# A change to a kernel

A Trainium2 kernel in raw Bass. Each change is traced through the code before it is run; then its result is given, and at the end why.

## The inputs

The reference program's inputs, by name, type and shape:

~~~text
x: float32 [6250, 128]
src: int32 [106250]
dst: int32 [106250]
edge_attr_64: float32 [106250, 64]
L0_gnn_W1: float32 [3, 128, 256]
L0_gnn_b1: float32 [3, 256]
L0_gnn_gamma: float32 [3, 256]
L0_gnn_beta: float32 [3, 256]
L0_gnn_W2: float32 [3, 256, 128]
L0_gnn_b2: float32 [3, 128]
L1_gnn_nw0: float32 [64, 128]
L1_gnn_ew0: float32 [64, 64]
L1_gnn_fnw0: float32 [128, 128]
L1_gnn_fnb0: float32 [128]
L1_gnn_few0: float32 [128, 128]
L1_gnn_feb0: float32 [128]
L1_gnn_g0: float32 [128]
L1_gnn_b0: float32 [128]
L1_gnn_nw1: float32 [64, 128]
L1_gnn_ew1: float32 [64, 128]
L1_gnn_fnw1: float32 [128, 128]
L1_gnn_fnb1: float32 [128]
L1_gnn_few1: float32 [128, 128]
L1_gnn_feb1: float32 [128]
L1_gnn_g1: float32 [128]
L1_gnn_b1: float32 [128]
L1_gnn_nw2: float32 [64, 128]
L1_gnn_ew2: float32 [64, 128]
L1_gnn_fnw2: float32 [128, 128]
L1_gnn_fnb2: float32 [128]
L1_gnn_few2: float32 [128, 128]
L1_gnn_feb2: float32 [128]
L1_gnn_g2: float32 [128]
L1_gnn_b2: float32 [128]
~~~

## The kernel

This version passes the check below. Parts that the changes do not touch are left out, as marked.

~~~python
from contextlib import ExitStack
import concourse.bass as bass
from concourse import mybir
F32, I32, BF16 = mybir.dt.float32, mybir.dt.int32, mybir.dt.bfloat16
U8, F8 = mybir.dt.uint8, mybir.dt.float8e4
F32R = mybir.dt.float32r
ALU = mybir.AluOpType
ACT = mybir.ActivationFunctionType
AX = mybir.AxisListType.X
N, E, D, DE, HID, HALF = 6250, 106250, 128, 64, 256, 64
ROW = D + HALF
L = 3
P = 128
TILE = 125
SPLIT = TILE // 16 * 16
CH = 250
NCH = N // CH
J = 4
GE = P * J
NG = -(-E // GE)
LAST = E - (NG - 1) * GE
W = P // 3
WW = 2 * W
NP = N + WW
GT = NG // 2
RING = 8
NPAIR, SLOTS = NG // 2, RING // 2
EPS_MSG, EPS = 1e-7, 1e-5
TINY = 1e-37
RANGE = 60.0
HC = 31 * RING
BEHIND = 3 * RING
# ... lines 33 to 61 stand in the diff
    return FIRST_STEP + before // STEP_COLUMNS
def slot_of(i):
    return (i if i < WHOLE else i - WHOLE - 1) % SLOTS3
def landed(layer, i):
    slot = slot_of(i)
# ... lines 67 to 69 left out
def dense_jobs():
    jobs = [(pairs_of(c) + 3, c * CH, pairs_of(c), True) for c in range(CUT // CH)]
    chunks = 0
    for r, (at, widths) in enumerate(REGIONS):
        for width in widths:
# ... lines 75 to 79 left out
    for ready, node, least, sparse in sorted(jobs):
        now = max(now + 1, ready)
        out.append((now, node, least, sparse))
# ... lines 83 to 91 stand in the diff
class At:
    def __init__(self, base, off):
# ... lines 94 to 111 left out
def wait(e, sem, i, m=1, c=None):
# ... lines 113 to 115 left out
def gnn_kernel(nc, a, out):
    with ExitStack() as ctx:
        def sb(name, shape, dt=F32):
            return ctx.enter_context(nc.sbuf_tensor(name, shape, dt))
        def sem(name):
            return ctx.enter_context(nc.semaphore(name))
# ... lines 122 to 125 left out
        adjacency = dram("adjacency", [(len(REGIONS) + 1) * SPAN * PITCH, 1], U8)
# ... lines 127 to 130 left out
        e0_few = dram("e0_few", [NG, P, GE])
        rel_rows = dram("rel_rows", [NG, J, P], BF16)
        xT_all = sb("xT", [P, 2 * NCH * D])
        xT = xT_all[:, 0:N]
# ... lines 135 to 141 stand in the diff
        mid_rows = second[0:TILE, :].rearrange("p (t d) -> p t d", d=D)
        mats = sb("mats", [P, len(MATS) * P])
# ... lines 144 to 152 left out
        Z0 = sb("Z0", [P, NP])
        Z1, Z2 = acc[:, 0, :], xT_all[:, :]
        with ExitStack() as under_ring:
            pair_rings = under_ring.enter_context(nc.sbuf_tensor("pair_rings", [P, 2 * SLOTS3 - 1, J, 2, 2 * D], F32R))
        ring = sb("ring", [P, RING, J, 320])
        msg = ring[:, :, :, 0:D]
# ... lines 159 to 165 stand in the diff
        window_all = sb("window_all", [P, RING, ROW], BF16)
        work = sb("work", [P, 6, GE])
# ... lines 168 to 173 left out
        slot = ring[:, :, :, :].rearrange("p s j c -> p s (j c)")
# ... lines 175 to 180 left out
        iota_w = sb("iota_w", [P, WW])
# ... lines 182 to 202 left out
        numerators = sb("numerators", [P, GE])
# ... lines 204 to 206 left out
        at = 5 * REACH
        HITS = (COLS + NEAR + 1) // 2
        same = [onehot[:, k, :, :].rearrange("p j w -> p (j w)")[:, 0:HITS].bitcast(BF16) for k in range(4)]
        spread, kept_edge, high_f, low_f, spread_f, spread_i, low_i = (second[:, at + k * COLS:at + (k + 1) * COLS] for k in (0, 1, 2, 3, 4, 5, 4))
        spread_i, low_i = spread_i.bitcast(I32), low_i.bitcast(I32)
        at += 6 * COLS
        count_8 = second[:, at:at + COLS // 4].bitcast(U8)
# ... lines 214 to 220 stand in the diff
        def rows_of(t, i):
            v = t.rearrange("(c p k) d -> c p k d", p=TILE, k=2)
# ... lines 223 to 227 left out
        def pair(k, width=CH):
# ... lines 229 to 234 left out
        def by_sixteens(e, to, of, done, rows=TILE):
            split = rows // 16 * 16
            e.dma_start(to[0:split], of[0:split]).then_inc(done, 16)
            e.dma_start(to[split:rows], of[split:rows]).then_inc(done, 16)
# ... lines 239 to 246 left out
        def setup_pool(e, S):
            e.memset(Z0[:, 0:HALF_Z], 0.0).then_inc(S("zeros"), 1)
# ... lines 249 to 259 left out
            e.memset(xT_all[:, N:NP], 0.0).then_inc(S("zeros"), 1)
            e.iota(spread, pattern=[[1, COLS]], base=len(REGIONS) * SPAN, channel_multiplier=0,
                   allow_small_or_imprecise_dtypes=True).then_inc(S("zeros"), 1)
            e.wait_ge(S("zeros"), 3)
        odd_rel = rel[:, :, :].rearrange("p (t k) j -> p t k j", k=2)[:, :, 1, :]
        steps_of_pairs = pair_step[:, :].rearrange("p (t o) -> p t o", o=1).broadcast_to([P, NPAIR, J])
        def setup_dve(e, S, done):
# ... lines 267 to 312 left out
            e.wait_ge(S("need"), 16)
# ... lines 314 to 343 left out
        def row_stats(e, S, rows, i, t=None):
# ... lines 345 to 386 left out
        def reached(e, sem, n):
            if n > 0:
                e.wait_ge(sem, n)
# ... lines 390 to 394 left out
        def pair_onehot(e, i, columns, to_hot=None):
            pairs = bass.ds(i.times(2), 2)
            to = rel[:, pairs, :].rearrange("p g j -> p (g j)").rearrange("p (j o) -> p j o", o=1).broadcast_to([P, 2 * J, WW])
# ... lines 398 to 421 left out
        def load_rows0(e, S, u):
            n = width_of(u)
            reached(e, S("v_mul"), u - 3)
            e.dma_start(rows0[u % 4][:, 0:n, :], rows_by_block[:, u * UNIT:u * UNIT + n, :]).then_inc(S(f"rows_in{u % 4}"), 16)
        def exp_rows0(e, S, u):
# ... lines 427 to 431 left out
            e.activation(values0[u % 4][:, 0:n, 0:D], rows0[u % 4][:, 0:n, :], ACT.Exp, bias=negc[:, :]).then_inc(S("v_exp"), 1)
        def times_rows0(e, S, u):
            n = width_of(u)
            e.wait_ge(S("v_exp"), u + 1)
            e.scalar_tensor_tensor(out=values0[u % 4][:, 0:n, D:2 * D], in0=rows0[u % 4][:, 0:n, :], scalar=EPS_MSG,
                                   in1=values0[u % 4][:, 0:n, 0:D], op0=ALU.add, op1=ALU.mult).then_inc(S("v_mul"), 1)
        def high_rows0(e, S, u):
            n = width_of(u)
            e.wait_ge(S("v_mul"), u + 1)
            reached(e, S(f"split_out{u % 2}"), 16 * (u // 2))
            e.activation(split0[u % 2][:, 0:n, 0, :].bitcast(F32R), values0[u % 4][:, 0:n, :], ACT.Copy).then_inc(S("v_high"), 1)
        def low_rows0(e, S, u):
            n = width_of(u)
            e.wait_ge(S("v_high"), u + 1)
            e.tensor_tensor(split0[u % 2][:, 0:n, 1, :].bitcast(F32R), values0[u % 4][:, 0:n, :], split0[u % 2][:, 0:n, 0, :],
                            ALU.subtract).then_inc(S("v_low"), 1)
        def store_split0(e, S, u):
            n = width_of(u)
            e.wait_ge(S("v_low"), u + 1)
            e.dma_start(parts_by_block[:, u * UNIT:u * UNIT + n, :], split0[u % 2][:, 0:n, :, :].rearrange("p n q x -> p n (q x)")
                        ).then_inc(S(f"split_out{u % 2}"), 16)
        def split_stored0(e, S):
            for b in range(2):
                e.wait_ge(S(f"split_out{b}"), 16 * len(range(b, UNITS, 2)))
# ... lines 456 to 475 left out
        def pair_gathers(e, S, i, whole):
            b = slot_of(i)
            for h in range(2):
                for j in range(J):
                    t = h * J + j
                    parts_at = half_slots[2 * b + h][:, j, :, :].rearrange("p q x -> p (q x)").bitcast(F32)
                    to, table = (pair_rows[:, b, t, 0:D], msg_table) if i < whole else (parts_at, split_table)
                    e.indirect_dma_start(out=to, out_offset=None, in_=table,
# ... lines 484 to 490 stand in the diff
                if i % EACH == 0 and n >= SCATTERS:
                    e.wait_ge(S(f"gather_spread{n % SCATTERS}"), 16 * EACH * (n // SCATTERS))
                if i % EACH == 0:
                    reached(e, S("few_e0"), 2 * pairs_behind(n))
                e.indirect_dma_start(out=adjacency, out_offset=bass.IndirectOffsetOnAxis(ap=spread_i[:, i:i + 1], axis=0),
# ... lines 496 to 502 left out
        def attributes_act(e, S):
            def step(i):
                if (i - 2).inside(NPAIR):
                    k = i - 2
                    for t in range(2):
# ... lines 508 to 510 left out
                        to = term_out[k.off % 2].rearrange("p g q -> p (g q)").rearrange("p (h t q) -> p t h q", t=2, q=P)[:, t, :, :]
                        e.activation(to, ps[2 + t][:, :].rearrange("p (h q) -> p h q", q=P), ACT.Copy).then_inc(S("term"), 1)
# ... lines 513 to 517 left out
        def attributes_pe(e, S):
            def step(i):
# ... lines 520 to 529 left out
                if (i - 1).inside(NPAIR):
# ... lines 531 to 540 left out
                    for t in range(2):
                        half = slice(t * HALF, (t + 1) * HALF)
                        e.matmul(ps[2 + t][:, :], few0_e[t][half, :], er0T[b][half, :, :], start=True, stop=True).then_inc(S("few_e0"), 1)
# ... lines 544 to 611 left out
        def attributes_dve(e, S):
            late = 2
# ... lines 614 to 620 stand in the diff
                wait(e, S("sums"), i - SLOTS)
                pair_onehot(e, i, columns).then_inc(S("onehot"), 1)
            def step(i):
                if i.base is None and i.off == 0:
                    onehot_of(i)
                if i.inside(NPAIR):
                    b = i.off % SLOTS
                    wait(e, S("e0"), i)
                    wait(e, S("sums"), i - SLOTS)
# ... lines 630 to 632 left out
                    wait(e, S("few_e0"), i - SLOTS, 2)
# ... lines 634 to 637 left out
                if (i - late).inside(NPAIR):
# ... lines 639 to 642 left out
                    to = Z0[0:HALF, bass.ds(w, WW)]
                    e.tensor_tensor(to, to, summed0(k), ALU.add).then_inc(S("agg0"), 1)
# ... lines 645 to 649 left out
        def setup_phase(again):
# ... lines 651 to 659 left out
            def sync(e, S):
# ... lines 661 to 667 left out
                e.dma_start(need.rearrange("p k g -> p (k g)"), a["need"]).then_inc(S("need"), 16)
# ... lines 669 to 697 left out
            def dve(e, S):
                e.memset(Z0[:, HALF_Z:NP], 0.0).then_inc(S("half_zero"), 1)
                done = [0]
                e.wait_ge(S("const"), 6)
                e.wait_ge(S("zeros"), 3)
# ... lines 703 to 726 left out
            def act(e, S):
                if not again:
                    e.wait_ge(S("zeros"), 1)
# ... lines 730 to 747 stand in the diff
                    by_sixteens(e, x_rows[:, at, :], a["x"][:, k * PART * D:(k + 1) * PART * D].rearrange("p (t d) -> p t d", d=D), S(f"x{k}"))
                row_roots(e, S)
                for i in range(STEPS + 2):
# ... lines 751 to 764 left out
                    e.activation(in_order(xT[:, at:at + n]), by_node(ps[4 + k % 4][:, 0:n]), ACT.Copy).then_inc(S("xT"), 1)
# ... lines 766 to 797 left out
        def node_general(who, e, S):
            if who == "dve":
                def step(i):
                    q = acc[:, 0, cols(i)]
                    e.reciprocal(q, acc[:, 0, cols(i)]).then_inc(S("quot"), 1)
                    wait(e, S("quot"), i, 3, 1)
                    e.tensor_tensor(q, q, acc[:, 1, cols(i)], ALU.mult).then_inc(S("quot"), 1)
# ... lines 805 to 862 left out
        def turn_rows(bank, rows, width=P):
# ... lines 864 to 867 left out
        def few0_of(e, bank, t, e0T):
            to = bank[:, :].rearrange("p (h t a q) -> p t h a q", h=2, t=2, a=2)[:, t, :, :, :]
# ... lines 870 to 1000 left out
        def gathered(e, S, i):
            s = i.off % RING
            wait(e, S(f"gather_rows{s}"), i, 8, 64 - 8 * s + 64 * L * sum(slot_of(k) == s // 2 for k in range(PAIRS)))
        def first_indices(e, S):
            for g in range(RING):
                e.activation(idx_ring[:, g, :], src_idx[:, g, :], ACT.Copy).then_inc(S("idx"), 1)
        def next_indices(e, S, i):
            if i.base is not None or i.off + RING < NG:
                e.activation(idx_ring[:, i.off % RING, :].rearrange("p (o j) -> p o j", o=1),
                             src_idx[:, bass.ds(i.times(1, RING), 1), :], ACT.Copy).then_inc(S("idx"), 1)
        def make_onehot(e, i, onehot):
            g = bass.ds(i.times(1), 1)
            to = rel[:, g, :].rearrange("p o j -> p (o j)").rearrange("p (j o) -> p j o", o=1).broadcast_to([P, J, W])
# ... lines 1014 to 1017 left out
        def edges_phase(layer):
            attr, term = layer == 0, layer == 1
            ready = layer == 0
            whole = 0 if ready else WHOLE
# ... lines 1022 to 1028 stand in the diff
            behind = acc[:, 0, CUT + WW:2 * NCH * D]
            behind_ring = flat_ring[:, SLOTS3 * 2 * J * 320:RING * J * 320]
            PARTS, VALUES = 4 * UNIT * D, 2 * UNIT * D
            values = [work[:, 2 * b:2 * b + 2, :].rearrange("p k q -> p (k q)") for b in range(3)] + [Z0[:, 0:VALUES]]
            values = [t.rearrange("p (n x) -> p n x", n=UNIT) for t in values]
            in_rows = [behind[:, PARTS + b * GE:PARTS + (b + 1) * GE] for b in range(2)] + [numerators[:, 0:GE], over_window[:, 0:GE]]
# ... lines 1035 to 1042 stand in the diff
            ALL_UNITS = len(REGIONS) * UNITS
            ALL_DUOS = len(REGIONS) * DUOS
# ... lines 1045 to 1050 stand in the diff
                return min(first_block(d) + 2, (d // DUOS + 1) * BLOCKS)
            def unit_of(n):
                return n // BLOCKS * UNITS + n % BLOCKS // UNIT
            def last_block(j):
                return min((j // UNITS) * BLOCKS + (j % UNITS + 1) * UNIT, (j // UNITS + 1) * BLOCKS)
# ... lines 1056 to 1059 left out
            def space_made(e, S):
                if not ready:
                    e.wait_ge(S("v_low"), UNITS)
                    for b in range(5):
                        e.wait_ge(S(f"split_out{b}"), stored_units(max(u for u in range(UNITS) if made_in(u) == b)))
            def blocks_of(u):
                return min(UNIT, BLOCKS - u * UNIT)
# ... lines 1067 to 1070 left out
            def units_at(i):
                if ready:
                    return []
                return range(2 + 4 * i, 6 + 4 * i) if i < 2 else range(10, UNITS + 1) if i == 2 else []
            def evacuated(i):
                return [r for r in range(len(REGIONS)) if step_of(BLOCKS * (r + 1) - 1) + 1 == i]
            def jobs_of(i):
# ... lines 1078 to 1084 stand in the diff
                for node, least, sparse in part_of_tail:
                    tail_number[node] = len(JOBS) + len(tail_number)
            def tail_bank(n):
# ... lines 1088 to 1094 left out
                e.wait_ge(S(f"gather_rows{2 * slot_of(k) + h}"), 64 * landed(layer, k))
            def sync(e, S):
                def load_rows(u):
# ... lines 1098 to 1122 stand in the diff
                    load_dense_rows(1)
                    e.dma_start(params[:, :], a["params"][layer, :, :]).then_inc(S("params"), 16)
                else:
# ... lines 1126 to 1128 left out
                    for u in range(4, UNITS):
                        load_rows(u)
# ... lines 1131 to 1139 stand in the diff
                    reached(e, S("sums"), free_after(i, whole))
                    if ready and i == SLOTS3 - 1:
                        e.wait_ge(S("agg_out"), 16)
                    if not ready and i == WHOLE:
                        for b in range(5):
                            e.wait_ge(S(f"split_out{b}"), stored_units(max(u for u in range(UNITS) if made_in(u) == b)))
                    pair_gathers(e, S, i, whole)
            def act(e, S):
                def exp_rows(u):
# ... lines 1149 to 1151 left out
                    e.activation(values[u % 4][:, 0:n, 0:D], in_rows[u % 4][:, 0:n, :], ACT.Exp, bias=negc[:, :]).then_inc(S("v_exp"), 1)
                def high_rows(u):
                    n = blocks_of(u)
                    e.wait_ge(S("v_mul"), u + 1)
                    if u >= 5:
                        e.wait_ge(S(f"split_out{made_in(u)}"), stored_units(u - 5))
                    e.activation(split[made_in(u)][:, 0:n, 0, :].bitcast(F32R), values[u % 4][:, 0:n, :], ACT.Copy).then_inc(S("v_high"), 1)
                def store_split(u):
                    n = blocks_of(u)
                    e.wait_ge(S("v_low"), u + 1)
# ... lines 1162 to 1181 left out
                def dense_high(d):
                    m = end_block(d) - first_block(d)
                    e.wait_ge(S("d_mul"), d + 1)
                    if d >= 2:
                        e.wait_ge(S("dense"), end_block(d - 2))
# ... lines 1187 to 1205 stand in the diff
                    if d + 1 < ALL_DUOS:
                        dense_exp(d + 1)
                    if d > DUOS and d % DUOS == 1:
                        keep_products(d // DUOS - 1)
# ... lines 1210 to 1217 left out
                for i in range(PAIRS + 3):
# ... lines 1219 to 1226 left out
                    if i == 0:
                        e.activation(acc[:, 0, 0:CUT + WW], xT_all[:, 0:CUT + WW], ACT.Copy).then_inc(S("kept"), 1)
# ... lines 1229 to 1234 left out
                    if whole <= k < PAIRS:
                        e.wait_ge(S("sums"), k + 1)
                        reached(e, S("turned"), k - whole - 1)
                        e.activation(by_node[k % 2], ps[k % 2][0:WW, 0:2 * D], ACT.Copy).then_inc(S("by_node"), 1)
# ... lines 1239 to 1255 left out
            def W1_of_tail(e, S, part_of_tail):
                for node, least, sparse in part_of_tail:
                    n = tail_number[node]
                    e.wait_ge(S("node" if sparse else "evacuated"), least)
# ... lines 1260 to 1264 left out
            def stats_of_tail(e, S, part_of_tail):
                for node, least, sparse in part_of_tail:
                    e.wait_ge(S("hid"), tail_number[node] + 1)
                    for h in range(2):
                        e.bn_stats(stat6[:, h, node // CH, :], hid(h, node)).then_inc(S("stats"), 1)
# ... lines 1270 to 1287 stand in the diff
                    k = i - 2
                    if whole <= k < PAIRS:
                        e.wait_ge(S("by_node"), k - whole + 1)
                        for kind in range(2):
# ... lines 1292 to 1321 left out
                    for n, node, least, sparse in jobs_of(i):
                        if n == 0:
                            e.wait_ge(S("params"), 16)
                        e.wait_ge(S("node" if sparse else "evacuated"), least)
                        reached(e, S("hid"), n)
# ... lines 1327 to 1333 stand in the diff
                for t in sums:
                    e.memset(t[:, 0, :], TINY).then_inc(S("zero"), 1)
                    e.memset(t[:, 1, :], 0.0).then_inc(S("zero"), 1)
                e.tensor_copy(columns, iota_w[:, :]).then_inc(S("zero"), 1)
                def times_rows(u):
                    n = blocks_of(u)
                    e.wait_ge(S("v_exp"), u + 1)
                    e.scalar_tensor_tensor(out=values[u % 4][:, 0:n, D:2 * D], in0=in_rows[u % 4][:, 0:n, :], scalar=EPS_MSG,
                                           in1=values[u % 4][:, 0:n, 0:D], op0=ALU.add, op1=ALU.mult).then_inc(S("v_mul"), 1)
                def low_rows(u):
                    n = blocks_of(u)
                    e.wait_ge(S("v_high"), u + 1)
                    e.tensor_tensor(split[made_in(u)][:, 0:n, 1, :].bitcast(F32R), values[u % 4][:, 0:n, :], split[made_in(u)][:, 0:n, 0, :],
                                    ALU.subtract).then_inc(S("v_low"), 1)
# ... lines 1348 to 1359 left out
                def dense_duo(d):
# ... lines 1361 to 1368 left out
                    e.tensor_tensor(two_parts[:, d % 2, 0:m, 1, :], dense_values[d % 2][:, 0:m, :], two_parts[:, d % 2, 0:m, 0, :].bitcast(F32),
                                    ALU.subtract).then_inc(S("d_low"), 1)
                if not ready:
                    times_rows(0)
                    for u in range(2):
                        unit(u)
                e.wait_ge(S("zero"), 2 * SLOTS + 1)
                def onehot_of(i):
                    reached(e, S("sums"), i - SLOTS + 1)
                    pair_onehot(e, At(None, i), columns, hot[i % SLOTS] if i < whole else hot_r[:, i % SLOTS, :, 0:WW]).then_inc(S("onehot"), 1)
                at_node = {}
                def add_up(k):
                    b = k % SLOTS
                    by = e.value_load(shifts[0:1, k:k + 1], min_val=0, max_val=WW)
# ... lines 1383 to 1385 left out
                    e.tensor_tensor(sums[b][:, :, 0:WW], sums[b - 1][:, :, bass.ds(by, WW)], turned(k), ALU.add).then_inc(S("acc"), 1)
                    at_node["w"] = e.value_load(places[0:1, k:k + 1], min_val=0, max_val=CUT)
                    e.wait_ge(S("acc"), k + 1)
                    e.reciprocal(aggr[k % 3], sums[b][:, 0, 0:WW]).then_inc(S("over"), 1)
                def divide(k):
                    b = k % SLOTS
                    e.wait_ge(S("over"), k + 1)
                    e.tensor_tensor(aggr[k % 3], aggr[k % 3], sums[b][:, 1, 0:WW], ALU.mult).then_inc(S("quot"), 1)
# ... lines 1394 to 1401 left out
                def dense_columns(r, c):
                    first = CUT + REGIONS[r][0] + sum(REGIONS[r][1][0:c])
                    width = REGIONS[r][1][c]
                    return acc[:, 0, in_acc(first):in_acc(first) + width], xT_all[:, first:first + width], width
                def keep_divisors(r):
# ... lines 1407 to 1421 stand in the diff
                    e.wait_ge(S("agg_out"), 16)
                    e.memset(hot_r[:, :, :, WW:P].bitcast(F32), 0.0).then_inc(S("blank"), 1)
                onehot_of(0)
                for i in range(PAIRS + 3):
# ... lines 1426 to 1439 left out
                    if i + 1 < PAIRS:
                        onehot_of(i + 1)
                    if placing:
                        divide(k)
# ... lines 1444 to 1450 stand in the diff
                    for n, node, least, sparse in jobs_of(i - 2):
                        e.wait_ge(S("hid"), n + 1)
                        for h in range(2):
                            e.bn_stats(stat6[:, h, node // CH, :], hid(h, node)).then_inc(S("stats"), 1)
                    if i == PAIRS:
                        stats_of_tail(e, S, TAIL[0])
                        stats_of_tail(e, S, TAIL[1])
                stats_of_tail(e, S, TAIL[2])
# ... lines 1459 to 1465 stand in the diff
                e.dma_start(params[:, :], a["params"][layer, :, :]).then_inc(S("params"), 16)
                edges_general(attr, term)("sync", e, S)
# ... lines 1468 to 1472 left out
        def nodes_phase(last, whole):
# ... lines 1474 to 1487 left out
            def pool(e, S):
                if last:
                    for i in range(NCH):
# ... lines 1491 to 1495 left out
                        e.tensor_tensor(mid_rows[:, tiles_of(k), :], mid_rows[:, tiles_of(k), :], hrow[i % 4],
                                        ALU.add).then_inc(S("rows"), 1)
# ... lines 1498 to 1503 left out
            def dve(e, S):
# ... lines 1505 to 1530 left out
                def last_rows(i):
                    if i.inside(NCH):
                        wait(e, S("W2"), i)
                        wait(e, S("rows"), i - 4)
# ... lines 1535 to 1541 left out
                    if (i - 3).inside(NCH):
                        k = i - 3
                        wait(e, S("rows"), k)
                        for t in range(2):
                            row_stats(e, S, mid_rows, k, t).then_inc(S("row_stats"), 1)
                def out_rows(i):
# ... lines 1548 to 1554 left out
                    if (i - 2).inside(NCH):
# ... lines 1556 to 1558 left out
                        e.tensor_copy(hrow[k.off % 4], ps[4 + k.off % 4][0:TILE, 0:2 * D].rearrange("p (k d) -> p k d", k=2)
                                      ).then_inc(S("rows"), 1)
# ... lines 1561 to 1571 left out
            def act(e, S):
# ... lines 1573 to 1589 left out
                if not last:
                    for i in SHARED:
                        e.wait_ge(S("rows"), i + 1)
                        by_sixteens(e, rows_of(msg_table[0:N, :], At(None, i)), hrow[i % 4], S(TABLE[i % 4]))
            def pe(e, S):
# ... lines 1595 to 1611 left out
                def out_rows(i):
# ... lines 1613 to 1619 left out
                    if (i - 1).inside(NCH):
                        k = i - 1
                        wait(e, S("x_new"), k)
                        wait(e, S("rows"), k - 4)
# ... lines 1624 to 1632 left out
            def sync(e, S):
                if last:
# ... lines 1635 to 1639 left out
                    rows = mid_rows.rearrange("p (c k) d -> p c (k d)", k=2)
                    for c in range(0, NCH, 2):
                        to = min(c + 2, NCH)
                        e.wait_ge(S("rows"), to)
                        by_sixteens(e, kept[:, c:to, :], rows[:, c:to, :], S("lasting_mid"))
                    return
                def step(i):
                    if i.base is None and i.off in SHARED:
                        return
                    wait(e, S("rows"), i)
# ... lines 1650 to 1663 left out
        def hidden_phase():
# ... lines 1665 to 1670 left out
            zero = spare[0:W, 2, 0:2 * ROW]
            def pe(e, S):
                def step(i):
# ... lines 1674 to 1686 left out
                    if (i - 3).inside(NCH):
# ... lines 1688 to 1690 left out
                        e.matmul(ps[4][:, 0:CH], lin["fnw0"][:, :], Z0[:, cols(k)], start=True, stop=True).then_inc(S("fnw0"), 1)
                    if (i - 5).inside(NCH):
# ... lines 1693 to 1697 left out
                        for t in range(2):
                            nodes = slice(k.times(CH, t), k.times(CH, CH), 2)
                            to = ps[6 + k.off % 2][0:TILE, t * ROW:(t + 1) * ROW]
# ... lines 1701 to 1796 left out
        def edge_layers_phase():
            X1 = [second[:, s * GE:(s + 1) * GE] for s in range(RING)]
            A, X2, C = ([work[:, 2 * n + b, :] for b in range(2)] for n in range(3))
            rows = ring[:, :, :, 0:ROW]
# ... lines 1801 to 2053 left out
        def output_phase(whole):
# ... lines 2055 to 2116 left out
            def dve(e, S):
                def step(i):
# ... lines 2119 to 2128 left out
                    if 0 <= i - 3 < len(left):
                        k = i - 3
                        rows = left[k][1] // 2
# ... lines 2132 to 2154 left out
        def final_nodes_phase():
# ... lines 2156 to 2165 left out
            zero = spare[0:W, 2, 0:2 * ROW]
# ... lines 2167 to 2172 left out
            def of(c, n=CH):
# ... lines 2174 to 2176 left out
            def pe(e, S):
                e.wait_ge(S("b2_cols"), 1)
                e.matmul(ps[7][0:TILE, 0:D], b2_cols, ident[:, :], start=True, stop=True).then_inc(S("b2_rows"), 1)
                for i in range(NCH + LAG + 5):
# ... lines 2181 to 2208 left out
                    if 0 <= k < NCH:
# ... lines 2210 to 2213 left out
                        for t in range(2):
                            to = ps[6 + k % 2][0:TILE, t * ROW:(t + 1) * ROW]
# ... lines 2216 to 2256 left out
            def dve(e, S):
# ... lines 2258 to 2285 left out
                for i in range(NCH + LAG + 7):
# ... lines 2287 to 2291 left out
                    if i < NCH:
# ... lines 2293 to 2296 left out
                        rows = mid_rows[:, 2 * i:2 * i + 2, :]
                        new = to_add[i % 2].rearrange("p (k d) -> p k d", k=2)
                        e.wait_ge(S("to_add"), i + 1)
                        e.scalar_tensor_tensor(out=rows, in0=new, scalar=0.0, in1=rows, op0=ALU.max, op1=ALU.add).then_inc(S("rows"), 1)
# ... lines 2301 to 2357 left out
            def sync(e, S):
# ... lines 2359 to 2365 left out
                rows = mid_rows.rearrange("p (c k) d -> p c (k d)", k=2)
# ... lines 2367 to 2396 left out
            def S(name):
                if name.startswith(("gather", "lasting")):
                    name = name + "_again" if again else name
                    if name not in gather_sems:
                        gather_sems[name] = sem(name)
                    return gather_sems[name]
                return shared[turn][used.index(name)]
# ... lines 2404 to 2431 left out
        def _(e):
            program(e, "sync")
        @block.gpsimd
        def _(e):
            program(e, "pool")
        @block.scalar
        def _(e):
            program(e, "act")
        @block.tensor
        def _(e):
            program(e, "pe")
        @block.vector
        def _(e):
            program(e, "dve")
_OUT = (N, D)
def laid_out(x, np):
# ... lines 2448 to 2457 left out
    need = np.zeros((2, NG), np.float32)
    need[1] = 2.0 ** 20
# ... lines 2460 to 2462 left out
    need[1, GROUP0] = CUT - 1
# ... lines 2464 to 2504 left out
~~~

## The check

Each version is built for the chip and then run in the instruction-level simulator with its race detector on. The run must end, and the outputs must be finite and agree with the reference within bounds. A version can fail by a data race, a semaphore race, a deadlock, NaN or inf, wrong values, a read of memory that it has not written, or a refusal by the build. The simulator fills memory that was never written with NaN and refuses most reads of bytes that still belong to an earlier tile.

## Change 1, to the kernel above

~~~diff
--- before.py
+++ after.py
@@ -33,29 +33,34 @@
 DONE = RING + 9
 NHC = (NG - BEHIND) // RING
 REST = (N - NHC * HC) // 3
-CUT = 2750
-PAIRS = 46
+CUT = 2500
+PAIRS = 42
 WHOLE = 5
 SLOTS3 = 3
-GROUP0 = 89
+GROUP0 = 81
 COLS = (NG - GROUP0) * J
 NEAR = 39
 REACH = COLS + 2 * NEAR
 BLOCKS = -(-N // P)
 NR = P * BLOCKS
-PITCH = 1024
+PITCH = 2048
 SPAN = 8192
 UNIT = 4
 UNITS = -(-BLOCKS // UNIT)
-REGIONS = [(0, [500, 500]), (1000, [500, 500]), (2000, [500, 500]), (3000, [500])]
+REGIONS = [(0, [500, 500, 250]), (1250, [500, 500, 250]), (2500, [500, 500, 250])]
+WIDEST = 1250
+COUNTS_ROW = 1280
+FILLS = 3
 CHUNKS = sum(len(widths) for _, widths in REGIONS)
 DUOS = -(-BLOCKS // 2)
-CASTS = 5
+CASTS = 4
 FIRST_STEP = 3
-STEP_COLUMNS = 4030
+STEP_COLUMNS = 4720
 def pairs_of(c):
     edges = 17 * CH * (c + 1)
     return min(PAIRS, -(-int(edges + 16 * (CH * (c + 1)) ** 0.5) // GE // 2) + 1)
+def chunks_before(r):
+    return sum(len(widths) for _, widths in REGIONS[0:r])
 def step_of(n):
     r, b = divmod(n, BLOCKS)
     before = sum(BLOCKS * sum(widths) for _, widths in REGIONS[0:r]) + b * sum(REGIONS[r][1])
@@ -83,9 +88,10 @@
     return out
 JOBS = [j for j in dense_jobs() if j[0] < PAIRS - 1]
 LATE = [j for j in dense_jobs() if j[0] >= PAIRS - 1]
+FIRST_OF_LAST = CHUNKS - len(REGIONS[-1][1]) + 1
 TAIL = [[(node, least, sparse) for _, node, least, sparse in LATE if sparse and least < PAIRS],
-        [(node, least, sparse) for _, node, least, sparse in LATE if not sparse and least == CHUNKS - 1],
-        [(node, least, sparse) for _, node, least, sparse in LATE if not sparse and least == CHUNKS],
+        [(node, least, sparse) for _, node, least, sparse in LATE if not sparse and least == FIRST_OF_LAST],
+        [(node, least, sparse) for _, node, least, sparse in LATE if not sparse and least > FIRST_OF_LAST],
         [(node, least, sparse) for _, node, least, sparse in LATE if sparse and least == PAIRS]]
 NJOBS = len(JOBS) + len(LATE)
 MATS = ["nw0", "few1", "fnw0", "fnw1", "fnw2", "nw2", "nw1", "ew0", "ew1", "ew2", "few0_e0", "few0_e1", "few0_h"]
@@ -135,7 +141,7 @@
         with ExitStack() as under_acc:
             under_acc.enter_context(nc.sbuf_tensor("under_acc", [P, 2 * NCH * D], F32))
             two_parts = under_acc.enter_context(nc.sbuf_tensor("two_parts", [P, 2, 2, 2, 2 * D], F32R))
-            casts = under_acc.enter_context(nc.sbuf_tensor("casts", [P, CASTS - 1, 1000], F32R))
+            casts = under_acc.enter_context(nc.sbuf_tensor("casts", [P, CASTS - 1, WIDEST], F32R))
         acc = sb("acc", [P, 2, 2 * NCH * D])
         second = acc[:, 1, :]
         x_rows = acc[0:TILE, 0, :].rearrange("p (t d) -> p t d", d=D)
@@ -159,7 +165,7 @@
         ex = ring[:, :, :, D:2 * D]
         with ExitStack() as under_onehot:
             under_onehot.enter_context(nc.sbuf_tensor("under_onehot", [P, 2 * J * WW], F32))
-            last_cast = under_onehot.enter_context(nc.sbuf_tensor("last_cast", [P, 1, 1000], F32R))
+            last_cast = under_onehot.enter_context(nc.sbuf_tensor("last_cast", [P, 1, WIDEST], F32R))
         onehot = sb("onehot", [P, RING, J, P])
         spare = sb("spare", [P, 4, GE])
         relb = spare[0:2 * W, 2:4, :].rearrange("p b q -> p (b q)").bitcast(BF16).rearrange("p (b q) -> p b q", b=4)
@@ -214,7 +220,7 @@
         at += COLS // 4
         ident_b = second[:, at:at + P // 2].bitcast(BF16)
         at += P // 2
-        need = second[0:1, at:at + 2 * NG].rearrange("p (k g) -> p k g", k=2)
+        need = slot[0:1, 7, 320:320 + 2 * NG].rearrange("p (k g) -> p k g", k=2)
         ps = [ctx.enter_context(nc.psum_tensor(f"ps{i}", [P, 512], F32)) for i in range(8)]
         def cols(i):
             return bass.ds(i.times(CH), CH) if not isinstance(i.times(CH), int) else slice(i.off * CH, (i.off + 1) * CH)
@@ -484,7 +490,7 @@
                                          in_offset=bass.IndirectOffsetOnAxis(ap=src_idx[:, 2 * i + h, j:j + 1], axis=0)
                                          ).then_inc(S(f"gather_rows{2 * b + h}"), 16)
         def scatters(e, S):
-            e.wait_ge(S("zero_fill"), 16 * 2 * len(REGIONS))
+            e.wait_ge(S("zero_fill"), 16 * FILLS * len(REGIONS))
             e.wait_ge(S("addresses"), 1)
             for i in range(COLS):
                 n = i // EACH
@@ -614,7 +620,7 @@
             columns = ps[6][:, 0:WW]
             e.tensor_copy(columns, iota_w[:, :]).then_inc(S("worse"), 1)
             e.wait_ge(S("worse"), 3)
-            e.wait_ge(S("zero_fill"), 16 * 2 * len(REGIONS))
+            e.wait_ge(S("zero_fill"), 16 * FILLS * len(REGIONS))
             e.wait_ge(S("rest_rows"), 16)
             e.wait_ge(S("rel_out"), 32)
             def onehot_of(i):
@@ -730,18 +736,13 @@
                     e.wait_ge(S("half_zero"), 1)
                     e.wait_ge(S("near"), 32)
                     for r in range(len(REGIONS)):
-                        for h in range(2):
-                            half = NR * PITCH // 2
-                            at = r * SPAN * PITCH + h * half
-                            whole_rows = sum(REGIONS[r][1]) > PITCH // 2
-                            if whole_rows:
-                                e.dma_start(adjacency[at:at + half, :].rearrange("(p x) o -> p (x o)", p=P),
-                                            Z0[:, 0:half // P // 4].bitcast(U8)).then_inc(S("zero_fill"), 16)
-                            else:
-                                half_rows = adjacency[r * SPAN * PITCH:r * SPAN * PITCH + NR * PITCH, :].rearrange("(p b d) o -> p b (d o)", b=BLOCKS, d=PITCH)
-                                at = slice(h * BLOCKS // 2, (h + 1) * BLOCKS // 2)
-                                zeros = Z0[:, 0:(at.stop - at.start) * PITCH // 8].bitcast(U8).rearrange("p (b d) -> p b d", d=PITCH // 2)
-                                e.dma_start(half_rows[:, at, 0:PITCH // 2], zeros).then_inc(S("zero_fill"), 16)
+                        width = sum(REGIONS[r][1])
+                        rows = adjacency[r * SPAN * PITCH:r * SPAN * PITCH + NR * PITCH, :].rearrange("(p b d) o -> p b (d o)", b=BLOCKS, d=PITCH)
+                        for h in range(FILLS):
+                            at = slice(h * BLOCKS // FILLS, (h + 1) * BLOCKS // FILLS)
+                            n = at.stop - at.start
+                            zeros = Z0[:, 0:-(-n * width // 4)].bitcast(U8)[:, 0:n * width].rearrange("p (b d) -> p b d", d=width)
+                            e.dma_start(rows[:, at, 0:width], zeros).then_inc(S("zero_fill"), 16)
                     e.dma_start(msg_table[N:NR, :], Z0[0:NR - N, 0:D]).then_inc(S("rest_rows"), 16)
                 for k in range(5):
                     at = slice(k * PART, (k + 1) * PART)
@@ -1022,7 +1023,7 @@
             late = 2
             sums = [flat_hot[:, SLOTS * 2 * J * WW + b * 4 * WW:SLOTS * 2 * J * WW + (b + 1) * 4 * WW].rearrange("p (k w) -> p k w", k=2)
                     for b in range(SLOTS)]
-            columns = ps[7][:, 0:WW]
+            columns = ps[0][:, 2 * D + 2 * WW:2 * D + 3 * WW]
             by_node = [work[0:WW, b, 0:2 * D] for b in range(2)]
             over_window = window_all[:, :, :].rearrange("p s c -> p (s c)").bitcast(F32)
             aggr = [over_window[:, GE + b * WW:GE + (b + 1) * WW] for b in range(3)]
@@ -1035,8 +1036,9 @@
             in_rows = [t.rearrange("p (n x) -> p n x", n=UNIT) for t in in_rows]
             split = [second[:, b * PARTS:(b + 1) * PARTS] for b in range(3)] + [behind_ring[:, 0:PARTS], behind[:, 0:PARTS]]
             split = [t.rearrange("p (n q x) -> p n q x", n=UNIT, q=2) for t in split]
-            counts = [spare[:, 2 * b:2 * b + 2, :].rearrange("p k q -> p (k q)").bitcast(U8).rearrange("p (n d) -> p n d", n=UNIT) for b in range(2)]
-            products = [numerators[:, 0:GE], over_window[:, 0:GE]]
+            count_bytes = spare[:, :, :].rearrange("p k q -> p (k q)").bitcast(U8)
+            counts = [count_bytes[:, b * 2 * COUNTS_ROW:(b + 1) * 2 * COUNTS_ROW].rearrange("p (n d) -> p n d", n=2) for b in range(3)]
+            products = [numerators[:, 0:GE], over_window[:, 0:GE], acc[:, 0, NP - CH:NP]]
             by_block = msg_table.rearrange("(p b) d -> p b d", b=BLOCKS)
             split_by_block = split_table.rearrange("(p b) x -> p b x", b=BLOCKS)
             ALL_BLOCKS = len(REGIONS) * BLOCKS
@@ -1045,6 +1047,14 @@
             dense_rows = [work[:, 2 + b, :].rearrange("p (n d) -> p n d", n=UNIT) for b in range(2)]
             dense_values = [work[:, 4 + b, :].rearrange("p (n x) -> p n x", n=2) for b in range(2)]
             cast_counts = [casts[:, b, :] for b in range(CASTS - 1)] + [last_cast[:, 0, :]]
+            def divisor_bank(c, width):
+                return ps[(2, 4, 7)[c]][:, 0:width]
+            def product_bank(c, width):
+                return ps[(3, 5)[c]][:, 0:width] if c < 2 else ps[7][:, 256:256 + width]
+            def product_stays(r, c):
+                return r == len(REGIONS) - 1 and c == 2
+            def duo_of(n):
+                return n // BLOCKS * DUOS + n % BLOCKS // 2
             def first_block(d):
                 return d // DUOS * BLOCKS + d % DUOS * 2
             def end_block(d):
@@ -1078,7 +1088,7 @@
                 return [(n, node, least, sparse) for n, (at, node, least, sparse) in enumerate(JOBS) if at == i]
             def hid(h, node):
                 return xT_all[:, node:node + CH] if h else acc[:, 0, in_acc(node):in_acc(node) + CH]
-            early, late_banks = ([4, 5], [2, 3]) if len(REGIONS[-1][1]) == 1 else ([2, 3], [4, 5])
+            early, late_banks = ([4, 5], [2, 3]) if len(REGIONS[-1][1]) == 1 else ([2, 3], [4, 5, 7])
             tail_banks = [6] * len(TAIL[0]) + early[0:len(TAIL[1])] + late_banks[0:len(TAIL[2])] + [6] * len(TAIL[3])
             tail_number = {}
             for part_of_tail in TAIL:
@@ -1098,25 +1108,22 @@
                     n = blocks_of(u)
                     reached(e, S("v_mul"), u - 3)
                     e.dma_start(in_rows[u % 4][:, 0:n, :], by_block[:, u * UNIT:u * UNIT + n, :]).then_inc(S(f"rows_in{u % 4}"), 16)
-                def load_counts(j):
-                    r, u = divmod(j, UNITS)
-                    n = blocks_of(u)
+                def load_counts(d):
+                    r = d // DUOS
+                    b, n = first_block(d) - r * BLOCKS, end_block(d) - first_block(d)
                     width = sum(REGIONS[r][1])
-                    if j >= 2:
-                        e.wait_ge(S("cast"), last_block(j - 2))
+                    if d >= 3:
+                        e.wait_ge(S("cast"), end_block(d - 3))
                     region = adjacency[r * SPAN * PITCH:r * SPAN * PITCH + NR * PITCH, :].rearrange("(p b d) o -> p b (d o)", b=BLOCKS, d=PITCH)
-                    to, of = counts[j % 2][:, 0:n, :], region[:, u * UNIT:u * UNIT + n, :]
-                    if width <= PITCH // 2:
-                        to, of = to[:, :, 0:PITCH // 2], of[:, :, 0:PITCH // 2]
-                    e.dma_start(to, of).then_inc(S(f"counts_in{j % 2}"), 16)
+                    e.dma_start(counts[d % 3][:, 0:n, 0:width], region[:, b:b + n, 0:width]).then_inc(S(f"counts_in{d % 3}"), 16)
                 def load_dense_rows(j):
                     u = j % UNITS
                     n = blocks_of(u)
                     if j >= 2:
                         e.wait_ge(S("d_mul"), duos_through(j - 2))
                     e.dma_start(dense_rows[j % 2][:, 0:n, :], by_block[:, u * UNIT:u * UNIT + n, :]).then_inc(S(f"dense_rows_in{j % 2}"), 16)
-                load_counts(0)
-                load_counts(1)
+                for d in range(3):
+                    load_counts(d)
                 if ready:
                     e.dma_start(agg_kept[:, :], Z0[0:HALF, 0:N]).then_inc(S("agg_out"), 16)
                     load_dense_rows(0)
@@ -1131,9 +1138,11 @@
                     e.wait_ge(S("v_low"), UNITS)
                     load_dense_rows(0)
                     load_dense_rows(1)
-                for j in range(2, ALL_UNITS):
-                    load_dense_rows(j)
-                    load_counts(j)
+                for d in range(3, ALL_DUOS):
+                    n = first_block(d)
+                    if n % BLOCKS % UNIT == 0 and unit_of(n) >= 2:
+                        load_dense_rows(unit_of(n))
+                    load_counts(d)
                 e.wait_ge(S("params"), 16)
             def pool(e, S):
                 for i in range(PAIRS):
@@ -1187,19 +1196,23 @@
                     e.activation(two_parts[:, d % 2, 0:m, 0, :], dense_values[d % 2][:, 0:m, :], ACT.Copy).then_inc(S("d_high"), 1)
                 def cast_block(n):
                     r = n // BLOCKS
-                    j, k = unit_of(n), n % BLOCKS % UNIT
+                    d = duo_of(n)
+                    k = n - first_block(d)
                     width = sum(REGIONS[r][1])
                     if k == 0:
-                        e.wait_ge(S(f"counts_in{j % 2}"), 16 * (j // 2 + 1))
+                        e.wait_ge(S(f"counts_in{d % 3}"), 16 * (d // 3 + 1))
                     reached(e, S("dense"), n - CASTS + 1)
                     if n == CASTS - 1:
                         reached(e, S("sums"), min(3, whole))
-                    e.activation(cast_counts[n % CASTS][:, 0:width], counts[j % 2][:, k, 0:width].bitcast(F8), ACT.Copy).then_inc(S("cast"), 1)
+                    e.activation(cast_counts[n % CASTS][:, 0:width], counts[d % 3][:, k, 0:width].bitcast(F8), ACT.Copy).then_inc(S("cast"), 1)
                 def keep_products(r):
                     for c, width in enumerate(REGIONS[r][1]):
+                        if product_stays(r, c):
+                            continue
                         e.wait_ge(S("dense"), BLOCKS * (r + 1))
-                        reached(e, S("evacuated"), 2 * (r - 1) + c + 1)
-                        e.activation(products[c][:, 0:width], ps[3 + 2 * c][:, 0:width], ACT.Copy).then_inc(S("product_kept"), 1)
+                        if r > 0:
+                            e.wait_ge(S("evacuated"), chunks_before(r - 1) + c + 1)
+                        e.activation(products[c][:, 0:width], product_bank(c, width), ACT.Copy).then_inc(S("product_kept"), 1)
                 def dense_duo(d):
                     if d == 0:
                         dense_exp(0)
@@ -1270,18 +1283,20 @@
             def pe(e, S):
                 def block(n):
                     r, b = divmod(n, BLOCKS)
-                    d = r * DUOS + b // 2
+                    d = duo_of(n)
                     e.wait_ge(S("d_low"), d + 1)
                     e.wait_ge(S("cast"), n + 1)
                     at = 0
                     for c, width in enumerate(REGIONS[r][1]):
                         if b == 0 and r > 0:
-                            e.wait_ge(S("divisor_kept"), 2 * (r - 1) + c + 1)
-                            e.wait_ge(S("product_kept"), 2 * (r - 1) + c + 1)
+                            e.wait_ge(S("divisor_kept"), chunks_before(r - 1) + c + 1)
+                            e.wait_ge(S("product_kept"), chunks_before(r - 1) + c + 1)
                         for kind in range(2):
+                            bank = product_bank(c, width) if kind else divisor_bank(c, width)
                             for q in range(2):
-                                ins = e.matmul(ps[2 + 2 * c + kind][:, 0:width], two_parts[:, d % 2, b % 2, q, kind * D:(kind + 1) * D],
-                                               cast_counts[n % CASTS][:, at:at + width], start=(b == q == 0), stop=(b == BLOCKS - 1 and q == 1))
+                                opens = b == q == 0 and not (c == 2 and kind == 1)
+                                ins = e.matmul(bank, two_parts[:, d % 2, b % 2, q, kind * D:(kind + 1) * D],
+                                               cast_counts[n % CASTS][:, at:at + width], start=opens, stop=(b == BLOCKS - 1 and q == 1))
                         at += width
                     ins.then_inc(S("dense"), 1)
                 for i in range(PAIRS + 3):
@@ -1327,7 +1342,7 @@
                         for h in range(2):
                             ins = e.matmul(ps[6][:, h * 256:h * 256 + CH], W1[:, h * P:(h + 1) * P], hid(0, node), start=True, stop=True)
                         ins.then_inc(S("W1"), 1)
-                    if i == PAIRS:
+                    if i == PAIRS + len(REGIONS[-1][1]) - 1:
                         W1_of_tail(e, S, TAIL[2])
                 W1_of_tail(e, S, TAIL[3])
             def dve(e, S):
@@ -1407,15 +1422,17 @@
                     for c in range(len(REGIONS[r][1])):
                         to, x, width = dense_columns(r, c)
                         e.wait_ge(S("dense"), BLOCKS * (r + 1))
-                        e.tensor_scalar(to, ps[2 + 2 * c][:, 0:width], TINY, None, ALU.max).then_inc(S("divisor_kept"), 1)
+                        e.tensor_scalar(to, divisor_bank(c, width), TINY, None, ALU.max).then_inc(S("divisor_kept"), 1)
                 def quotients(r, c):
                     to, x, width = dense_columns(r, c)
-                    n = 2 * r + c
+                    n = chunks_before(r) + c
+                    product = product_bank(c, width) if product_stays(r, c) else products[c][:, 0:width]
                     e.wait_ge(S("divisor_kept"), n + 1)
                     e.reciprocal(to, to).then_inc(S("dense_over"), 1)
                     e.wait_ge(S("dense_over"), n + 1)
-                    e.wait_ge(S("product_kept"), n + 1)
-                    e.tensor_tensor(to, to, products[c][:, 0:width], ALU.mult).then_inc(S("dense_quot"), 1)
+                    if not product_stays(r, c):
+                        e.wait_ge(S("product_kept"), n + 1)
+                    e.tensor_tensor(to, to, product, ALU.mult).then_inc(S("dense_quot"), 1)
                     e.wait_ge(S("dense_quot"), n + 1)
                     e.tensor_tensor(to, to, x, ALU.add).then_inc(S("evacuated"), 1)
                 if ready:
@@ -1444,7 +1461,7 @@
                         place(k)
                     for d in duos_at(i):
                         dense_duo(d)
-                    for c in range(2):
+                    for c in range(3):
                         for r in evacuated(i - c):
                             if c < len(REGIONS[r][1]):
                                 quotients(r, c)
@@ -1459,7 +1476,7 @@
                 stats_of_tail(e, S, TAIL[3])
                 e.wait_ge(S("stats"), 2 * NJOBS)
             names = ("params kept over quot node exp mexp acc sums turned by_node zero onehot W1 hid stats "
-                     "rows_in0 rows_in1 rows_in2 rows_in3 dense_rows_in0 dense_rows_in1 v_exp v_mul v_high v_low counts_in0 counts_in1 dense divisor_kept product_kept "
+                     "rows_in0 rows_in1 rows_in2 rows_in3 dense_rows_in0 dense_rows_in1 v_exp v_mul v_high v_low counts_in0 counts_in1 counts_in2 dense divisor_kept product_kept "
                      "d_exp d_mul d_high d_low cast agg_out blank "
                      "dense_over dense_quot evacuated").split() + [f"split_out{b}" for b in range(5)]
             def general_sync(e, S):
~~~

### Trace

1. The diff, hunk by hunk.
- Constants: CUT 2500, PAIRS 42, GROUP0 81 (COLS = (208−81)·4 = 508, was 476), PITCH 2048, three regions of widths 500, 500, 250, CASTS 4, FILLS 3.
- `chunks_before`; TAIL split by `FIRST_OF_LAST` = 9−3+1 = 7.
- `casts` becomes [P,3,1250], `last_cast` [P,1,1250].
- `need` moves from `second` to ring slot 7.
- `zero_fill` waits, and the fill loop of `adjacency`.
- `columns` moves from ps[7] to ps[0].
- `counts`: three buffers in `spare`; a third `products` buffer in `acc`.
- `divisor_bank`, `product_bank`, `product_stays`, `duo_of`; `late_banks` gains 7.
- `load_counts` per duo; `cast_block`, `keep_products`, PE `block`, `keep_divisors`, `quotients`; TAIL[2] issued two steps later; semaphore `counts_in2`.

2. Space and shapes. `casts` falls from 16000 to 15000 B. `onehot` holds 8·4·128 = 4096 floats; `under_onehot` takes 2·4·84 = 672, and `last_cast` ends at 1922. `spare` holds 4·512·4 = 8192 B; three `counts` take 3·2560 = 7680. Regions cover 3750 = N − CUT nodes. All fit.

3. `need`. A slot row has 4·320 = 1280 floats and 320+416 = 736 fits. The DMA increments `need` and DVE has `e.wait_ge(S("need"), 16)`. Other setup users of slot 7 stand in left-out lines.

4. Zero fill. 3·3 DMAs give 144 = 16·FILLS·3, matching both waits. Slices are 0:16, 16:32, 32:49; the largest needs 17·1250/4 → 5313 floats of Z0, under NP = 6334. Both halves of Z0 are waited (`zeros` 1, `half_zero` 1). `load_counts` reads `0:width`, exactly the filled bytes. The top address is 4·8192·2048 = 2^26; the address arithmetic is left out, with separate `high_f`, `low_f` names.

5. Counts ring. BLOCKS = 49, DUOS = 25, ALL_DUOS = 75. d = 3 reuses buffer 0 after `cast` ≥ end_block(0) = 2. d = 24 holds one block (48), end_block 49. d = 27 waits `cast` ≥ 49 and reuses buffer 0. ACT waits `counts_in{d%3}` ≥ 16·(d//3+1); d = 74 gives buffer 2 and 400 = 25 loads. One load per semaphore is in flight.

6. Dense rows. Region 0: d = 4 is block 8, unit 2, through d = 24, unit 12. d = 25 is n = 49, unit 13, and d = 27 unit 14. Every unit from 2 to 38 is loaded once, in order. Load j waits `d_mul` of unit j−2, whose duos lie before d, so no cycle forms.

7. `columns` in ps[0]. WW = 84, so it occupies columns 424 to 508 of 512. The DVE writes it once by `e.tensor_copy(columns, iota_w[:, :])` and `pair_onehot` takes it for every pair i. Does another engine touch ps[0]? ACT does: `e.activation(by_node[k % 2], ps[k % 2][0:WW, 0:2 * D], ...)` for `whole <= k < PAIRS`, after `sums` ≥ k+1. So the sums of even pairs are produced in ps[0] columns 0:256, partitions 0 to 83, and PSUM from matmuls means PE. The Trainium skill, page "PSUM — Partial Sum Buffer", states that two engines on one bank and quadrant at once collide, reads against reads included, even at disjoint columns.

8. Ordering in ps[0]. `onehot_of(i)` waits only `sums` ≥ i − SLOTS + 1 = i − 3. Take layer 0, whole = 0. `onehot_of(1)` at DVE step 0 has a bound of −2, so no wait. Pair 0's sums need `onehot` ≥ 1, from the earlier instruction only. The DVE read of ps[0] for pair 1 is thus unordered against PE's write of pair 0 into ps[0], and against ACT's read for k = 0. Middle trip: `onehot_of(21)` waits `sums` ≥ 18 (pairs up to 17), while pair 20 writes ps[0]. Last: `onehot_of(41)` waits 38, while pair 40 writes ps[0]. Lines 1426 to 1439 precede the call and are left out. A wait there could order against pair i−2, but PE's pair i is released by the previous onehot, and that does not order it after the next one. The offset 2·D + 2·WW suggests `turned` also lives in this bank; its definition is left out. The old ps[7] had no other printed user in this phase. This is a bank conflict at disjoint bytes.

9. ps[7] accumulation. At b = 0, c = 2: kind 0, q = 0 opens with `start=True` and clears the bits of the whole bank; the product group at columns 256:506 has `opens` false, finds clear bits and overwrites, then adds. This is the first idiom the same page allows, with disjoint columns. By that page's rule for the bits, the values hold.

10. ps[7] at a region boundary. After `dense` ≥ 49, DVE `keep_divisors(0)` reads ps[2], ps[4], ps[7][0:250]; ACT `keep_products(0)` reads ps[3], ps[5], ps[7][256:506]. Both wait only `dense` ≥ 49 for r = 0; for r = 1 ACT adds `evacuated` ≥ 3, which belongs to region 0. Nothing orders ACT's read of bank 7 against DVE's read of it. This is a second bank conflict, read against read. PE's reopening at c = 2 waits `divisor_kept` and `product_kept` ≥ 3, which covers both readers.

11. Counters. `divisor_kept` reaches 9. `product_kept` reaches 3, 6, then 8 if region 2 is kept; `quotients(2,0)` and `(2,1)` wait 7 and 8, and `(2,2)` skips the wait. step_of(146) = 3 + (122500+60000)//4720 = 41, so evacuated(42) = [2], and its quotients run at i = 42, 43, 44, inside `range(45)`. PE issues TAIL[2] at i = 44; bank 7 is reused there after `evacuated` ≥ 9, which follows the product read.

12. `products[2]` = acc[:,0, 6084:6334]. `behind` spans 2584:6400, with `split[4]` at 2584:4632 and `in_rows` to 5656, so no overlap. Dense columns take 3750 floats from 2584 if `in_acc` adds WW (left out), ending at 6334; then 6084:6334 is the last chunk's own destination. `keep_divisors(2)` writes it after `dense` ≥ 147. `quotients(1,2)` reads it earlier on the same DVE queue, at step_of(97)+3 = 31, and later DVE waits lie between. `product_stays` avoids the overwrite in region 2.

13. Weighing. Space and counters close. Two unordered sharings of a PSUM bank are new. The ps[0] one comes first, at pair 0 of layer 0, and recurs on every even pair with a write on one side; the ps[7] one follows at block 49. The bytes are disjoint in both, so whether they are reported turns on the detector judging by bank, which the check names as a failure. The forecast is a data race on ps[0].

Verdict before the run: it fails with a data race (chance of passing: 30 in 100).

### Result

The version failed with a data race.

~~~text
PsumBankConflict: PSUM bank conflict (core 0): PE WRITE(ps0) and the earlier DVE READ(ps0) both use PSUM bank 0, partitions 0-31, and nothing orders them: the earlier instruction is DVE instruction #654 and engine PE is only synchronized with DVE instructions through #652.
Prior Instruction I-35125 : DVE TensorTensor out=[dt.float32r@hot_r_set+2048:[[4096, 128], [128, 8], [1, 84]]] in=[dt.float32@rel_set+16:[[832, 128], [1, 8], [0, 84]], dt.float32@ps0_set+424:[[512, 128], [0, 8], [1, 84]]] op=AluOpType.is_equal  update:S[phase1_sem12]++1
Current Instruction I-18916 :  PE Matmult wait:S[gather_rows0]>=64 out=[dt.float32@ps0_set:[[512, 128], [1, 256]]] in=[dt.float32r@pair_rings_set:[[10240, 128], [1, 256]], dt.float32r@hot_r_set:[[4096, 128], [1, 128]]] start_tensor_calc=True stop_tensor_calc=False tile_size=(128, 128) tile_position=(0, 0) 
~~~

## Why change 1 failed

Another version passed the same check. Against the failing version:

~~~diff
--- before.py
+++ after.py
@@ -43,17 +43,17 @@
 REACH = COLS + 2 * NEAR
 BLOCKS = -(-N // P)
 NR = P * BLOCKS
-PITCH = 2048
+PITCH = 1024
 SPAN = 8192
 UNIT = 4
 UNITS = -(-BLOCKS // UNIT)
-REGIONS = [(0, [500, 500, 250]), (1250, [500, 500, 250]), (2500, [500, 500, 250])]
-WIDEST = 1250
-COUNTS_ROW = 1280
+REGIONS = [(0, [500, 500]), (1000, [500, 500]), (2000, [500, 500]), (3000, [500, 250])]
+WIDEST = 1000
+COUNTS_ROW = 1024
 FILLS = 3
 CHUNKS = sum(len(widths) for _, widths in REGIONS)
 DUOS = -(-BLOCKS // 2)
-CASTS = 4
+CASTS = 5
 FIRST_STEP = 3
 STEP_COLUMNS = 4720
 def pairs_of(c):
@@ -1023,7 +1023,7 @@
             late = 2
             sums = [flat_hot[:, SLOTS * 2 * J * WW + b * 4 * WW:SLOTS * 2 * J * WW + (b + 1) * 4 * WW].rearrange("p (k w) -> p k w", k=2)
                     for b in range(SLOTS)]
-            columns = ps[0][:, 2 * D + 2 * WW:2 * D + 3 * WW]
+            columns = iota_w[:, :]
             by_node = [work[0:WW, b, 0:2 * D] for b in range(2)]
             over_window = window_all[:, :, :].rearrange("p s c -> p (s c)").bitcast(F32)
             aggr = [over_window[:, GE + b * WW:GE + (b + 1) * WW] for b in range(3)]
@@ -1212,6 +1212,8 @@
                         e.wait_ge(S("dense"), BLOCKS * (r + 1))
                         if r > 0:
                             e.wait_ge(S("evacuated"), chunks_before(r - 1) + c + 1)
+                        if c == 2:
+                            e.wait_ge(S("divisor_kept"), chunks_before(r) + c + 1)
                         e.activation(products[c][:, 0:width], product_bank(c, width), ACT.Copy).then_inc(S("product_kept"), 1)
                 def dense_duo(d):
                     if d == 0:
@@ -1349,7 +1351,6 @@
                 for t in sums:
                     e.memset(t[:, 0, :], TINY).then_inc(S("zero"), 1)
                     e.memset(t[:, 1, :], 0.0).then_inc(S("zero"), 1)
-                e.tensor_copy(columns, iota_w[:, :]).then_inc(S("zero"), 1)
                 def times_rows(u):
                     n = blocks_of(u)
                     e.wait_ge(S("v_exp"), u + 1)
@@ -1387,7 +1388,7 @@
                     times_rows(0)
                     for u in range(2):
                         unit(u)
-                e.wait_ge(S("zero"), 2 * SLOTS + 1)
+                e.wait_ge(S("zero"), 2 * SLOTS)
                 def onehot_of(i):
                     reached(e, S("sums"), i - SLOTS + 1)
                     pair_onehot(e, At(None, i), columns, hot[i % SLOTS] if i < whole else hot_r[:, i % SLOTS, :, 0:WW]).then_inc(S("onehot"), 1)
~~~

The change sets `columns = ps[0][:, 2 * D + 2 * WW:2 * D + 3 * WW]`, offset 256 + 168 = 424, the message's `ps0_set+424`. Bank 0 also takes PE's sums of even pairs at columns 0:256.

The DVE instruction is `onehot_of(2)`: `rel_set+16` is 8·2, and `hot_r_set+2048` is slot 2. Its wait, `reached(e, S("sums"), i - SLOTS + 1)`, has bound −1 and emits nothing. PE's instruction opens pair 0 of layer 0 (`gather_rows0` ≥ 64, `hot_r_set` offset 0). PE is ordered after DVE only through #652, likely `onehot_of(0)`, so #654 is unordered against the write.

The rule comes from the Trainium skill, "PSUM — Partial Sum Buffer": two engines must not use one bank and quadrant at once, even at disjoint columns. The message applies the same rule. A chip would be harmed when the two overlap: that page reports status 1004 and wrong data for colliding reads (not run).

In the original kernel the same wait was safe because `columns` lay in `ps[7]`, with DVE its only printed user in this phase. The passing version sets `columns = iota_w[:, :]`, drops the copy and lowers the `zero` wait to `2 * SLOTS`. The one-hot then reads SBUF only, which cures the fault.

The trace in hindsight. Steps 7 and 8 decided it. They named `onehot_of(1)`; the message names `onehot_of(2)`, unwaited for the same reason.

Step 7 is false in "partitions 0 to 83": the matmul writes 128 partitions, and `0:WW` is ACT's read.

Steps 7 and 8 inferred PE's write and its `onehot` wait from left-out lines; the message confirms the write. Steps 3, 4 and 12 left unprinted lines open. Step 13's doubt is settled: the detector judges by bank.

Step 10's second fault, ACT and DVE both reading `ps[7]`, was not run. The passing version lacks it: no region has a third width, so `c == 2` never occurs, and a `divisor_kept` wait was added.

To carry over. When a change moves a tile into the free columns of a PSUM bank already in use, even a read-only constant, list every engine that touches that bank and quadrant. Check that a semaphore orders each cross-engine pair, since disjoint columns give no protection.
